# A change to a kernel

A Trainium2 kernel in raw Bass. Each change is traced through the code before it is run; then its result is given, and at the end why.

## The kernel

This version passes the check below. Parts that the changes do not touch are left out, as marked.

~~~python
import concourse.bass as bass
from concourse import mybir
from contextlib import ExitStack
F32 = mybir.dt.float32
F32R = mybir.dt.float32r
F16 = mybir.dt.float16
I32 = mybir.dt.int32
U32 = mybir.dt.uint32
ALU = mybir.AluOpType
ACT = mybir.ActivationFunctionType
AX = mybir.AxisListType
class Tally:
    def __init__(self, sem):
        self.sem, self.n, self.off = sem, 0, 0
    def mark(self, ins):
        ins.then_inc(self.sem, 1)
        self.n += 1
        return self.n + self.off
    def now(self):
        return self.n + self.off
def program(nc, x, src, dst, rel, ln_w, w_rel, w_root, conv_b, wo, rw, rb, w1, b1, w2, b2, sw1, sb1, sw2, sb2, out):
    N, D = x.shape
    E = src.shape[0]
    R, _, F = w_rel.shape
    NE, _, HID = w1.shape
    NS = sw1.shape[0]
    NX = NE + NS
    P = 128
    T = -(-N // P)
    rows = [min(P, N - t * P) for t in range(T)]
    KD = D // P
    KH = HID // P
    NP = 628
    NL = NP // 2
    CE = 125
    CG = 4
# ... lines 37 to 51 stand in the diff
    DH = D // 2
    TOPK = 2
    NT = (TOPK * N + NE * (P - 1)) // P
# ... lines 55 to 58 left out
    with ctx:
        def sb(name, shape, dt=F32):
            return ctx.enter_context(nc.sbuf_tensor(name, shape, dt))
        def sem(name):
            return ctx.enter_context(nc.semaphore(name))
        xt = sb("xt", [P, 2, KD, NP], F32R)
        y_acc = sb("y_acc", [P, T, D])
        ident = sb("ident", [P, P])
        W_REL, W_ROOT, W_O = R * KD * F, KD * F, KF * D
        UNIT = KD * HID
# ... lines 69 to 97 left out
        big = sb("big", [P, max(T * R * ND, 6 * D)])
        h0 = [big[:, i * D:(i + 1) * D] for i in range(2)]
        xn = [big[:, (2 + i) * D:(3 + i) * D] for i in range(2)]
        dst_i, rel_i = (big[0:G, 5 * D + i * EG:5 * D + (i + 1) * EG].bitcast(I32) for i in range(2))
        assert 5 * D + 2 * EG <= big.shape[1]
        lnw_row = big[:, 4 * D:5 * D]
        a_t = big[:, 0:T * R * ND].rearrange("p (s r d) -> p s r d", s=T, r=R)
# ... lines 105 to 108 left out
        SLOT = KD * F
        raw = sb("raw", [P, 2 * SLOT])
        slot = [raw[:, i * SLOT:(i + 1) * SLOT] for i in range(2)]
# ... lines 112 to 115 left out
        sw2_raw = sb("sw2_raw", [P, UNIT])[:, :]
        h_in_at = D + 2 * HID + T * (P + NT)
        h_in = [tile[:, h_in_at + i * HID:h_in_at + (i + 1) * HID] for i in range(2)]
        assert h_in_at + 2 * HID <= KF * D
        xrow = nc.dram_tensor("xrow", [N, D], F32).ap()
        yrow = nc.dram_tensor("yrow", [NT * P, D], F32).ap()
        HF = F + 2
        h_at = {0: SLOT - 2 * R * HF, 1: SLOT - R * HF, 2: 0, 3: SLOT, 4: SLOT + R * HF}
# ... lines 124 to 149 stand in the diff
        rb_row = sb("rb_row", [P, NE])
        b1_rows = sb("b1_rows", [NS * KH, P])
        b1_t = sb("b1_t", [P, NS * KH])
        b1_sb = sb("b1_sb", [NE, HID])
        b1_tile = sb("b1_tile", [P, KH, NT])
        zeros = sb("zeros", [1, 512], F16)
        st = sb("st", [P, 2, 6])
        mv = sb("mv", [P, T, 2])
        rstd = sb("rstd", [P, T])
        minus_half = sb("minus_half", [P, 1])
        rstd_1 = sb("rstd_1", [P, T])
# ... lines 161 to 173 stand in the diff
        top = sb("top", [P, T, 8])
        top_i = sb("top_i", [P, T, 8], U32)
        top_f = sb("top_f", [P, T, 2])
# ... lines 177 to 187 left out
        before = sb("before", [P, P], F16)
        iota_p = sb("iota_p", [P, P], F16)
        iota_t = sb("iota_t", [P, NT])
        ones_f = sb("ones_f", [P, NT])
# ... lines 192 to 213 left out
        ps = [ctx.enter_context(nc.psum_tensor(f"ps{i}", [P, 2, 512], F32)) for i in range(4)]
# ... lines 215 to 220 left out
        s_small = sem("s_small")
# ... lines 222 to 230 left out
        s_const = sem("s_const")
        s_hi = sem("s_hi")
        s_lo = sem("s_lo")
        s_v = sem("s_v")
# ... lines 235 to 243 stand in the diff
        s_rms = sem("s_rms")
        s_h0 = sem("s_h0")
        s_xh = sem("s_xh")
        s_n = sem("s_n")
# ... lines 248 to 258 stand in the diff
        s_hs = sem("s_hs")
        s_agg = sem("s_agg")
# ... lines 261 to 269 left out
        s_rw = sem("s_rw")
# ... lines 271 to 320 left out
        def _(sp):
# ... lines 322 to 345 left out
            for part in range(3):
                sp.dma_start(b2_raw[part * B_GAP:part * B_GAP + NE, :], b2).then_inc(s_b2, 16)
                sp.dma_start(b2_raw[part * B_GAP + NE:part * B_GAP + NX, :], sb2).then_inc(s_b2, 16)
            def keep_x3(t):
                sp.wait_ge(s_x3, t + 1)
                for at, n in row_parts(rows[t]):
                    sp.dma_start(xrow[t * P + at:t * P + at + n, :], x3[t % 2][at:at + n, :]).then_inc(s_x3d[t % 2], 16)
# ... lines 353 to 372 left out
            def load_first_w2(e):
                sp.wait_ge(s_lo, U_SW1 + NS - e)
                sp.dma_start(slot[e][:, 0:UNIT].rearrange("p (k n) -> p k n", k=KH), w2v[e]).then_inc(s_sp[e], 16)
# ... lines 376 to 385 left out
            for i in range(NT):
# ... lines 387 to 391 left out
                sp.dma_start(big[:, bass.ds(ring * UNIT, UNIT)].rearrange("p (k n) -> p k n", k=KD),
                             w1v[bass.ds(e, 1)].rearrange("e p k n -> (e p) k n"), cond=new).then_inc(s_w1[i % 2], 16)
                if i >= 2:
                    sp.wait_ge(r_w2lo, i - 1)
                sp.dma_start(raw[:, bass.ds(ring * SLOT, UNIT)].rearrange("p (k n) -> p k n", k=KH),
                             w2v[bass.ds(e, 1)].rearrange("e p k n -> (e p) k n"), cond=new).then_inc(s_w2[i % 2], 16)
                if i == 7:
                    load_sw2(1)
            for t in range(T):
                sp.wait_ge(f_acc, 4 * t + 4)
# ... lines 402 to 408 stand in the diff
                     (kf2(slot[1], KD), rel_hl[0][:, 1], rel_hl[1][:, 1]),
                     (kf2(slot[0], KD), root_hl[0], root_hl[1]),
                     (wo_raw[0], wo_hl[0][0:FK, 0:2], wo_hl[1][0:FK, 0:2]),
                     (wo_raw[1], wo_hl[0][0:frows[2], 2], wo_hl[1][0:frows[2], 2])]
        def unit_lo(eng, n):
# ... lines 414 to 443 stand in the diff
            k.mark(pool.memset(xt[:, :, :, N:NP].bitcast(F32), 0.0))
            k.mark(pool.memset(gate[:, :, :], 0.0))
            k.mark(pool.memset(minus_half[:, :], -0.5))
            k.mark(pool.memset(ones_h[:, :], 1.0))
            k.mark(pool.memset(ones_f[:, :], 1.0))
            k.mark(pool.memset(before[:, :], 1.0))
            k.mark(pool.iota(iota_p[:, :], [[1, P]], base=0, channel_multiplier=0,
                             allow_small_or_imprecise_dtypes=True))
            k.mark(pool.iota(iota_t[:, :], [[1, NT]], base=0, channel_multiplier=0,
                             allow_small_or_imprecise_dtypes=True))
            k.mark(pool.iota(token[:, :], [[P, T]], base=0, channel_multiplier=1,
                             allow_small_or_imprecise_dtypes=True))
# ... lines 456 to 462 stand in the diff
            k.mark(pool.affine_select(out=ident[:, :], in_=ident[:, :], compare_op=ALU.not_equal, fill=1.0,
                                      base=0, pattern=[[-1, P]], channel_multiplier=1))
            assert k.n == N_CONST
            own = Tally(s_p)
            pool.wait_ge(s_const, N_CONST)
            def row_scale(t, n):
# ... lines 469 to 477 left out
                pool.tensor_scalar(nmr[0:r, t:t + 1], mv[0:r, t, 0:1], rstd[0:r, t:t + 1], -1.0,
                                   ALU.mult, ALU.mult).then_inc(s_ln, 1)
            row_scale(0, 0)
            for t in range(T):
# ... lines 482 to 485 left out
                own.mark(pool.tensor_scalar(rms[0:r, t:t + 1], sumsq[0:r, t:t + 1], 1.0 / D, 1e-6,
                                            ALU.mult, ALU.add))
# ... lines 488 to 493 stand in the diff
            for t in range(T):
# ... lines 495 to 501 stand in the diff
                pool.tensor_scalar(y_acc[0:r, t, :], y_acc[0:r, t, :], rstd_1[0:r, t:t + 1], nmr[0:r, t:t + 1],
                                   ALU.mult, ALU.add).then_inc(s_xh, 1)
# ... lines 504 to 517 left out
            for k in range(2 * T):
# ... lines 519 to 521 left out
                pool.indirect_dma_start(cg[k % NCG], None, yrow, bass.IndirectOffsetOnAxis(at_i[:, j, t:t + 1], 0)) \
                    .then_inc(s_cg[k % NCG], 16)
        def unit_views(e, second):
            return (kf2(sw2_raw, KH), *sw2_hl[e]) if second else (kf2(slot[1 - e][:, 0:UNIT], KD), *sw1_hl[e])
# ... lines 526 to 537 stand in the diff
            return bank[:, 0, 0:F], [[(0, bank[:, 1, 0:F + 1])],
                                     [(0, bank[:, 1, F + 1:512]), (cut, bank[:, 0, F:2 * F + 1 - cut])]]
# ... lines 540 to 544 left out
        def _(act):
            v = Tally(s_a)
            for to, frm in ((dst_i, dst), (rel_i, rel), (src_i, src)):
                act.dma_start(to, frm.rearrange("(p e) -> p e", e=EG)).then_inc(s_edge, 16)
            act.dma_start(b1_rows[:, :], sb1.rearrange("e (m p) -> (e m) p", p=P)).then_inc(s_b1, 16)
            act.dma_start(b1_sb[:, :], b1).then_inc(s_b1, 16)
            def split_rows(t, n):
                act.wait_ge(s_xr, n + 1)
                act.activation(xt[:, 0, :, t * P:t * P + rows[t]],
                               ps_rows(n)[:, :, 0:rows[t]], ACT.Copy).then_inc(s_xhi, 1)
            def unit_hi(n):
                raw_v, hi_v, _ = gnn_units[n]
                if n < 3:
                    act.wait_ge(s_raw[n % 2], 16 * (n // 2 + 1))
                else:
                    act.wait_ge(s_wo[n - 3], 16 * (1 if n == 3 else len(row_parts(frows[2]))))
                    act.wait_ge(s_h, T)
                act.activation(hi_v, raw_v, ACT.Copy).then_inc(s_hi, 1)
            def h_out(t):
                act.wait_ge(s_h, t + 1)
                act.wait_ge(s_lo, 3)
                act.activation(h_rel[t][0:rows[t], :, 0:F], ps[h_bank(t)][0:rows[t], :, 0:F], ACT.Copy).then_inc(s_hs, 1)
            for s in range(T + 1):
                if s < T:
                    t, r = s, rows[s]
                    act.wait_ge(s_ln, t + 1)
                    if t >= 2:
                        act.wait_ge(s_xr, t - 1)
                        act.wait_ge(s_n, t - 1)
                    v.mark(act.activation(h0[t % 2][0:r, :], y_acc[0:r, t, :], ACT.Identity,
                                          bias=nmr[0:r, t:t + 1], scale=rstd[0:r, t:t + 1]))
                    act.wait_ge(s_a, v.n)
                    act.activation(xn[t % 2][0:r, :], h0[t % 2][0:r, :], ACT.Square,
                                   accum_out=sumsq[0:r, t:t + 1]).then_inc(s_h0, 1)
                if s == 1:
                    unit_hi(0)
                if s >= 1:
# ... lines 582 to 629 stand in the diff
                    act.wait_ge(s_sw2, 16 * (e + 1))
                else:
                    act.wait_ge(s_raw[1 - e], 16 * (2 + (e == 1)))
                act.activation(hi_v, raw_v, ACT.Copy).then_inc(s_hi, 1)
            def rows_out(t):
                r = rows[t]
                act.wait_ge(s_ln, T + t + 1)
                if t >= 2:
                    act.wait_ge(s_xr, T + t - 1)
                    act.wait_ge(s_x3d[t % 2], 16 * (t // 2))
                act.activation(x3[t % 2][0:r, :], y_acc[0:r, t, :], ACT.Identity,
                               bias=nmr[0:r, t:t + 1], scale=rstd[0:r, t:t + 1]).then_inc(s_x3, 1)
# ... lines 642 to 668 left out
            act.activation(g_t.rearrange("p (a n) -> p a n", a=2), ps[0][0:2 * NE, :, 0:NL],
                           ACT.Copy).then_inc(s_gts, 1)
            act.wait_ge(s_gd, 1)
            act.activation(ge[:, :], gd[:, :], ACT.Exp).then_inc(s_ge, 1)
            def hidden(q):
                act.wait_ge(f_h, q + 1)
                if q < 2:
                    act.wait_ge(s_x3d[q], 16 * sum(len(row_parts(rows[t])) for t in range(q, T, 2)))
                    act.wait_ge(s_xr, 2 * T)
                else:
                    act.wait_ge(f_lo, q - 1)
                act.activation(g_sb[q % 2].rearrange("p (a n) -> p a n", a=2), hidden_bank(q)[:, :, 0:NL],
                               ACT.Gelu, bias=b1_t[:, q:q + 1]).then_inc(f_g, 1)
            def hidden_hi(q):
                act.wait_ge(f_m, q + 1)
                act.activation(ht_hl[0][:, q, :], g_sb[q % 2], ACT.Copy).then_inc(f_hi, 1)
# ... lines 685 to 690 left out
            def tile_gelu(i):
# ... lines 692 to 696 left out
                for m in range(KH):
                    ins = act.activation(h_act[i % 2][:, m, :], ps[3][:, i % 2, m * P:(m + 1) * P], ACT.Gelu,
                                         bias=b1_tile[:, m, i:i + 1])
# ... lines 700 to 706 left out
            def w2_hi(i, ring):
# ... lines 708 to 710 left out
                act.activation(w2_hl[i % 2][0], raw[:, bass.ds(ring * SLOT, UNIT)].rearrange("p (k n) -> p k n", k=KH),
                               ACT.Copy).then_inc(r_w2hi, 1)
# ... lines 713 to 728 left out
            for i in range(NT):
# ... lines 730 to 739 left out
                if i == 5:
                    act.wait_ge(s_b2, 96)
                    act.activation(b2_hl, b2_raw, ACT.Copy).then_inc(s_b2hi, 1)
        @block.vector
        def _(dve):
            v = Tally(s_v)
            def step(ins):
                v.mark(ins)
                dve.wait_ge(s_v, v.n)
            dve.wait_ge(s_const, N_CONST)
# ... lines 750 to 757 left out
            def split_rows_lo(t, n):
                dve.wait_ge(s_xhi, n + 1)
# ... lines 760 to 788 stand in the diff
                    stats(s + 1, s + 1, s_x[s + 1], 16 * len(row_parts(rows[s + 1])))
                if s in (3, 4):
                    unit_lo(dve, s - 3)
                t = s - 1
                if 0 <= t < T:
# ... lines 794 to 797 left out
                    dve.scalar_tensor_tensor(xn[t % 2][0:r, :], h0[t % 2][0:r, :], rms[0:r, t:t + 1],
                                             lnw_row[0:r, :], ALU.mult, ALU.mult).then_inc(s_n, 1)
                t = s - 2
# ... lines 801 to 830 stand in the diff
            def split_lo(e, second):
                raw_v, hi_v, lo_v = unit_views(e, second)
                dve.wait_ge(s_hi, (U_SW2 if second else U_SW1) + e + 1)
                dve.tensor_tensor(lo_v, raw_v, hi_v.bitcast(F32), ALU.subtract).then_inc(s_lo, 1)
            dve.wait_ge(s_convb, 16)
            for s in range(T + 2):
                t = s - 1
                if 0 <= t < T:
                    dve.wait_ge(s_yhi, t + 1)
                    for k in range(KF):
                        f, r = frows[k], rows[t]
                        ins = dve.tensor_tensor(yt_hl[1][0:f, k, 0:r], ps[2 + t % 2][0:f, 1, k * P:k * P + r],
# ... lines 843 to 849 left out
                if s < T:
# ... lines 851 to 868 left out
                    dve.scalar_tensor_tensor(z_sb[0:r, :], e_sb[0:r, :], -1.0, z_sb[0:r, :],
                                             ALU.add, ALU.add).then_inc(s_y, 1)
                t = s - 1
                if 0 <= t < T:
# ... lines 873 to 875 left out
                    dve.tensor_tensor(y_acc[0:r, t, :], y_acc[0:r, t, :],
                                      ps[0][0:r, :, :].rearrange("p a n -> p (a n)"), ALU.add).then_inc(s_x2, 1)
# ... lines 878 to 923 left out
            for j in range(2):
                ins = dve.tensor_tensor(hot_hi[:, j * T:(j + 1) * T, :], hot_hi[:, j * T:(j + 1) * T, :],
# ... lines 926 to 1005 left out
            for i in range(NT):
# ... lines 1007 to 1014 left out
                if i == 5:
                    dve.wait_ge(s_b2hi, 1)
                    dve.tensor_tensor(b2_hl[2 * B_GAP:KB], b2_raw[2 * B_GAP:KB, :], b2_hl[2 * B_GAP:KB].bitcast(F32),
                                      ALU.subtract).then_inc(s_b2lo, 1)
            dve.wait_ge(s_wt, 1)
            dve.tensor_copy(w_t[:, 0:N], ps[1][0:KB, :, :].rearrange("p a n -> p (a n)")[:, 0:N]).then_inc(s_wts, 1)
            def add_routed(k):
# ... lines 1022 to 1025 left out
                dve.scalar_tensor_tensor(y_acc[0:r, t, :], cg[k % NCG][0:r, :], pr[0:r, j, t:t + 1], y_acc[0:r, t, :],
                                         ALU.mult, ALU.add).then_inc(f_acc, 1)
            def add_block(b):
# ... lines 1029 to 1031 left out
                dve.tensor_tensor(y_acc[0:rows[t], t, h * DH:(h + 1) * DH], y_acc[0:rows[t], t, h * DH:(h + 1) * DH],
                                  ps[2 + b % 4 // 2][0:rows[t], b % 2, :], ALU.add).then_inc(f_acc, 1)
# ... lines 1034 to 1037 left out
        def _(pe):
            def hilo(out_ap, parts, start=True, stop=True):
                n = 3 * len(parts)
                k = 0
                for (lh, ll), (rh, rl) in parts:
                    for a, b in ((lh, rh), (lh, rl), (ll, rh)):
# ... lines 1044 to 1061 stand in the diff
                pe.wait_ge(ready, t + 1)
                if n >= 2:
                    pe.wait_ge(s_xlo, n - 1 if n < T else n)
                for k in range(KD):
                    ins = pe.transpose(ps_rows(n)[:, k, 0:rows[t]], source[t % 2][0:rows[t], k * P:(k + 1) * P],
                                       ident[0:rows[t], 0:rows[t]])
# ... lines 1068 to 1077 stand in the diff
                            [((xt[:, 0, k, cols], xt[:, 1, k, cols]), (rel_hl[0][:, r, k], rel_hl[1][:, r, k]))
# ... lines 1079 to 1090 stand in the diff
                    for r in range(R):
# ... lines 1092 to 1101 stand in the diff
                    ins = hilo(ps[h_bank(t)][0:rows[t], r, 0:F],
                               [((xt[:, 0, k, cols], xt[:, 1, k, cols]), (rel_hl[0][:, r, k], rel_hl[1][:, r, k]))],
# ... lines 1104 to 1141 stand in the diff
                cols = slice(t * P, t * P + rows[t])
                return hilo(agg_views(t)[0], [((xt[:, 0, k, cols], xt[:, 1, k, cols]), (root_hl[0][:, k], root_hl[1][:, k]))
                                       for k in range(KD)], start=whole, stop=whole)
            def aggregate(t, r, tiles, start=True, stop=True):
                cols = slice(t * P, t * P + rows[t])
# ... lines 1147 to 1169 left out
            def gates(a):
                for k in range(KD):
                    for n in range(2):
                        ins = pe.matmul(ps[0][0:2 * NE, a, 0:NL], rw_hl[:, k, :, :].rearrange("p a e -> p (a e)"),
                                        xt[:, n, k, a * NL:(a + 1) * NL],
                                        start=(k == 0 and n == 0), stop=(k == KD - 1 and n == 1))
                return ins
            def up_half(e, m, a):
                return hilo(hidden_bank(KH * e + m)[:, a, 0:NL],
                            [((sw1_hl[e][0][:, k, m * P:(m + 1) * P], sw1_hl[e][1][:, k, m * P:(m + 1) * P]),
# ... lines 1180 to 1191 stand in the diff
                if s >= 2:
                    rows_t(x3, s_x3, s - 2, T + s - 2)
                aggregate(s, 1, slot0 + slot1).then_inc(s_agg, 1)
# ... lines 1195 to 1220 left out
            pe.wait_ge(s_rw, 2)
# ... lines 1222 to 1234 left out
            for t in range(T + 1):
                o = ps[1][:, 1, t * NE:(t + 1) * NE]
                last = min(t, T - 1)
# ... lines 1238 to 1341 left out
def kernel(**inputs):
# ... lines 1343 to 1347 left out
    for name in INS:
        a = np.ascontiguousarray(inputs[name])
        arrays[f"in_{name}"] = a
        args.append(nc.dram_tensor(f"in_{name}", a.shape, mybir.dt.from_np(a.dtype), kind="ExternalInput").ap())
# ... lines 1352 to 1354 left out
~~~

## The check

Each version is built for the chip and then run in the instruction-level simulator with its race detector on. The run must end, and the outputs must be finite and agree with the reference within bounds. A version can fail by a data race, a semaphore race, a deadlock, NaN or inf, wrong values, a read of memory that it has not written, or a refusal by the build. The simulator fills memory that was never written with NaN and refuses most reads of bytes that still belong to an earlier tile. The race detector takes semaphore waits and drains, with what follows from them, as order. Queue order serves between TensorE's matmuls and transposes, except in the row-tile case below; on another engine it does not order a compute instruction's write after an earlier compute instruction's read, whatever the distance. It also counts as data races, when nothing orders them, two engines on one PSUM bank and 32-partition quadrant, reads included; two matmuls from different row tiles of one tiling mode into one bank and quadrant; and two Pool instructions in which different Q7 cores both read or both write the same 16 partitions, the cores being counted from each operand's start partition. A wait on an engine's compute instruction covers its earlier compute instructions. Most reads of SBUF or PSUM bytes last written under another tensor's name are refused, padding included.

## Change 1, to the kernel above

~~~diff
--- before.py
+++ after.py
@@ -37,15 +37,12 @@
     EG = CG * CE
     G = E // EG
     assert G * EG == E
-    H_PARTS = 4
-    assert H_PARTS <= G
-    KEYS = R * N
-    WK = 126
-    WD = WK // R
-    NW = -(-KEYS // WK)
-    ND = NW * WD
-    assert NW * WK <= 2048
-    NSRC = T * P
+    assert G <= P
+    WD = 20
+    ND = N + WD
+    NW = -(-N // WD)
+    NM = T * R * WD
+    assert NM <= 512 and NW * WD <= ND and P <= 256 and NM < 2048
     FK = 96
     KF = -(-F // FK)
     frows = [min(FK, F - k * FK) for k in range(KF)]
@@ -124,26 +121,31 @@
         assert T == len(h_at) and 3 * R * HF <= SLOT and SLOT - 2 * R * HF >= D
         h_rel = [raw[:, h_at[t]:h_at[t] + R * HF].rearrange("p (r f) -> p r f", r=R) for t in range(T)]
         work = sb("work", [P, 2 * D])
-        src_i = work[0:G, 0:EG].bitcast(I32)
-        key_f = work[0:G, EG:2 * EG]
-        src_f = work[0:G, 2 * EG:3 * EG]
-        hot_at = CG * WK // 2
-        key_hot = work[0:CE, 0:hot_at].bitcast(F16).rearrange("p (c k) -> p c k", c=CG)
-        src_hot = [work[0:CE, hot_at + c * NSRC // 2:hot_at + (c + 1) * NSRC // 2].bitcast(F16) for c in range(CG)]
-        dif_at = hot_at + CG * NSRC // 2
-        key_dif = work[0:CE, dif_at:dif_at + CG * WK // 2].bitcast(F16).rearrange("p (c k) -> p c k", c=CG)
-        assert dif_at + CG * WK // 2 <= 2 * D
+        dst_f, lo_f, hr_f = (work[0:G, i * EG:(i + 1) * EG] for i in range(3))
+        hi_i = work[0:G, 3 * EG:4 * EG].bitcast(I32)
+        src_i = sw2_raw[0:G, 0:EG].bitcast(I32)
+        N_SH, N_MH = 8, 5
+        src_hot = [sw2_raw[0:CE, i * P * CG // 2:(i + 1) * P * CG // 2].bitcast(F16)
+                   .rearrange("p (k c) -> p k c", c=CG) for i in range(N_SH)]
+        key_hot = [work[0:CE, i * NM * CG // 2:(i + 1) * NM * CG // 2].bitcast(F16)
+                   .rearrange("p (k c) -> p k c", c=CG) for i in range(N_MH)]
+        assert N_SH * P * CG // 2 <= UNIT and N_MH * NM * CG // 2 <= 2 * D
         x3 = [work[:, i * D:(i + 1) * D] for i in range(2)]
         y_out = [work[:, i * D:(i + 1) * D] for i in range(2)]
         g_sb = [work[:, i * NP:(i + 1) * NP] for i in range(2)]
         late = sb("late", [P, D])
-        iota = late[:, 0:NW * WK // 2].bitcast(F16)
+        iota_s = late[:, 0:P * CG // 2].bitcast(F16).rearrange("p (k c) -> p k c", c=CG)
+        iota_m = late[:, P * CG // 2:(P + NM) * CG // 2].bitcast(F16).rearrange("p (k c) -> p k c", c=CG)
         b2_raw = late[0:KB, :]
         mid = sb("mid", [P, 3 * F])
         z_sb, m_sb, e_sb = (mid[:, i * F:(i + 1) * F] for i in range(3))
         g_t = mid[0:2 * NE, 0:NP]
-        key_t = mid[0:CE, 0:CG * G].rearrange("p (j g) -> p j g", j=CG)
-        src_t = mid[0:CE, CG * G:2 * CG * G].rearrange("p (j g) -> p j g", j=CG)
+        EC = CG * G
+        lo_t = mid[0:CE, 0:EC // 2].bitcast(F16).rearrange("p (g c) -> p g c", c=CG)
+        v_t = mid[0:CE, EC // 2:EC].bitcast(F16).rearrange("p (g c) -> p g c", c=CG)
+        hr_t, far_t, off_t, in_t = (mid[0:CE, (1 + i) * EC:(2 + i) * EC].rearrange("p (g c) -> p g c", c=CG)
+                                    for i in range(4))
+        assert 5 * EC <= 3 * F
         bias_row = sb("bias_row", [P, F])
         rw_sb = sb("rw_sb", [P, KD, NE])
         rw_hl = sb("rw_hl", [P, KD, 2, NE], F32R)
@@ -161,13 +163,16 @@
         nmr = sb("nmr", [P, T])
         sumsq = sb("sumsq", [P, T])
         rms = sb("rms", [P, T])
-        kmm = sb("kmm", [G, 2])
-        kmm_b = sb("kmm_b", [G, 2, NW])
-        first_key = sb("first_key", [NW, 1])
-        last_key = sb("last_key", [NW, 1])
-        down, up, act_a, act_b = (late[0:NW, D - (i + 1) * G:D - i * G] for i in range(4))
-        rng = sb("rng", [NW, 4])
-        win = sb("win", [1, 2 * NW], I32)
+        ends = sb("ends", [G, 2])
+        d0_rows = sb("d0_rows", [G, P])
+        over = sb("over", [G, 1])
+        d0_b = sb("d0_b", [CE, G])
+        d0_i = sb("d0_i", [1, G], I32)
+        far_n = sb("far_n", [1, 2], I32)
+        far_f = sb("far_f", [1, 2])
+        w_base = sb("w_base", [CE, 1])
+        far_d, far_m, far_u = (sb(f"far_{n}", [CE, CG]) for n in "dmu")
+        far_v = sb("far_v", [CE, CG], F16)
         cnt = sb("cnt", [P, R])
         inv = sb("inv", [P, R])
         gate = sb("gate", [P, T, NE])
@@ -235,9 +240,8 @@
         s_a = sem("s_a")
         s_kf = sem("s_kf")
         s_kt = sem("s_kt")
-        s_rng = sem("s_rng")
-        s_rt = sem("s_rt")
-        s_win = sem("s_win")
+        s_grp = sem("s_groups")
+        s_az = sem("s_azero")
         s_ln = sem("s_ln")
         s_p = sem("s_p")
         s_mv = sem("s_mv")
@@ -248,11 +252,13 @@
         s_xr = sem("s_xr")
         s_xhi = sem("s_xhi")
         s_xlo = sem("s_xlo")
-        s_hot = [sem(f"s_hot{u}") for u in range(2)]
-        s_used = [sem(f"s_used{u}") for u in range(2)]
-        s_dif = [sem(f"s_dif{u}") for u in range(2)]
-        s_eq = [sem(f"s_eq{u}") for u in range(2)]
-        s_c = sem("s_c")
+        s_hot = sem("s_hot")
+        s_cnt = sem("s_counted")
+        s_add = sem("s_added")
+        s_fh = sem("s_farhot")
+        s_fc = sem("s_farcount")
+        s_fw = sem("s_farwindow")
+        s_far = sem("s_far")
         s_ones = sem("s_ones")
         s_at = sem("s_at")
         s_h = sem("s_h")
@@ -402,7 +408,7 @@
                 for at, n in row_parts(rows[t]):
                     sp.dma_start(out[t * P + at:t * P + at + n, :], y_acc[at:at + n, t, :]).then_inc(s_out, 16)
             sp.wait_ge(s_out, 16 * sum(len(row_parts(r)) for r in rows))
-        N_CONST = 21
+        N_CONST = 19
         def kf2(v, n):
             return v.rearrange("p (k n) -> p k n", k=n)
         gnn_units = [(kf2(slot[0], KD), rel_hl[0][:, 0], rel_hl[1][:, 0]),
@@ -414,30 +420,18 @@
             raw_v, hi_v, lo_v = gnn_units[n]
             eng.wait_ge(s_hi, n + 1)
             eng.tensor_tensor(lo_v, raw_v, hi_v.bitcast(F32), ALU.subtract).then_inc(s_lo, 1)
-        def next_regs(eng, w, window=None, needs_first=True):
-            if w + 1 == NW:
-                return None
-            first = eng.value_load(win[0:1, w + 1:w + 2], min_val=0, max_val=G - H_PARTS) if needs_first else None
-            number = eng.value_load(win[0:1, NW + w + 1:NW + w + 2], min_val=H_PARTS, max_val=G)
-            return first, number, 0 if window is None else window[2] + window[1]
-        def group_of(first, j):
-            return nc.s_assert_within(
-                first + j, 0, G - 1, skip_runtime_bounds_check_because=
-                "first + number is the end of the window's range, at most G whatever the keys are")
+        def far_loops(eng):
+            return (eng.value_load(far_n[0:1, 0:1], min_val=1, max_val=NW),
+                    eng.value_load(far_n[0:1, 1:2], min_val=1, max_val=G))
         @block.gpsimd
         def _(pool):
             k = Tally(s_const)
             k.mark(pool.memset(ident[:, :], 0.0))
-            k.mark(pool.iota(iota, [[1, NW * WK]], base=0, channel_multiplier=0,
+            k.mark(pool.iota(iota_s, [[1, P], [0, CG]], base=0, channel_multiplier=0,
                              allow_small_or_imprecise_dtypes=True))
-            k.mark(pool.iota(first_key[:, :], [[0, 1]], base=0, channel_multiplier=WK,
+            k.mark(pool.iota(iota_m, [[1, NM], [0, CG]], base=1, channel_multiplier=0,
                              allow_small_or_imprecise_dtypes=True))
-            k.mark(pool.iota(last_key[:, :], [[0, 1]], base=WK - 1, channel_multiplier=WK,
-                             allow_small_or_imprecise_dtypes=True))
-            k.mark(pool.iota(down, [[-1, G]], base=G, channel_multiplier=0,
-                             allow_small_or_imprecise_dtypes=True))
-            k.mark(pool.iota(up, [[1, G]], base=1, channel_multiplier=0,
-                             allow_small_or_imprecise_dtypes=True))
+            k.mark(pool.memset(w_base[:, :], -float(WD)))
             k.mark(pool.iota(e_idx[:, :], [[1, NE]], base=0, channel_multiplier=0,
                              allow_small_or_imprecise_dtypes=True))
             k.mark(pool.memset(zeros[:, :], 0.0))
@@ -456,7 +450,7 @@
             k.mark(pool.iota(e_row[:, :], [[0, 1]], base=0, channel_multiplier=1,
                              allow_small_or_imprecise_dtypes=True))
             k.mark(pool.memset(w_sb[:, :, :], 0.0))
-            pool.wait_ge(s_const, 14)
+            pool.wait_ge(s_const, 12)
             k.mark(pool.affine_select(out=before[:, :], in_=before[:, :], compare_op=ALU.is_ge, fill=0.0,
                                       base=-1, pattern=[[1, P]], channel_multiplier=-1))
             pool.wait_ge(s_const, 1)
@@ -488,6 +482,16 @@
                 pool.wait_ge(s_p, own.n)
                 pool.tensor_tensor(rms[0:r, t:t + 1], rms[0:r, t:t + 1], minus_half[0:r, :],
                                    ALU.pow).then_inc(s_rms, 1)
+            last = (T - 1) % 2
+            pool.wait_ge(s_kt, 1)
+            pool.memset(big[:, 5 * D:], 0.0).then_inc(s_az, 1)
+            pool.wait_ge(s_n, T - 1)
+            pool.memset(h0[1 - last], 0.0).then_inc(s_az, 1)
+            pool.wait_ge(s_xr, T - 1)
+            pool.memset(xn[1 - last], 0.0).then_inc(s_az, 1)
+            pool.wait_ge(s_xr, T)
+            for v in (h0[last], xn[last], lnw_row):
+                pool.memset(v, 0.0).then_inc(s_az, 1)
             pool.wait_ge(s_lo, 2)
             unit_lo(pool, 2)
             pool.wait_ge(s_lo, 3)
@@ -495,7 +499,7 @@
                 pool.memset(h_rel[t][:, :, F:HF], 1.0).then_inc(s_ones, 1)
             for n in range(3, NG):
                 unit_lo(pool, n)
-            pool.wait_ge(s_c, NW)
+            pool.wait_ge(s_at, 1)
             pool.memset(late[:, :], 0.0).then_inc(s_z, 1)
             for t in range(T):
                 r = rows[t]
@@ -526,12 +530,10 @@
         def h_bank(t):
             return 3 - t % 2
         h_steps = [(t, r, k) for t in range(2, T) for r in range(R) for k in range(KD)]
-        h_slots = H_PARTS * (NW - 2)
-        def steps_of(slot):
-            return h_steps[len(h_steps) * slot // h_slots:len(h_steps) * (slot + 1) // h_slots]
-        def tiles_done(w):
-            return [t for part in range(H_PARTS) for t, r, k in steps_of(H_PARTS * (w - 1) + part)
-                    if (r, k) == (R - 1, KD - 1)] if 1 <= w <= NW - 2 else []
+        def steps_of(g):
+            return h_steps[len(h_steps) * g // G:len(h_steps) * (g + 1) // G]
+        def count_bank(n):
+            return ps[n % 4 // 2][:, n % 2, 0:NM]
         def agg_views(t):
             bank = ps[2 + t % 2][0:rows[t]]
             cut = 512 - (F + 1)
@@ -582,48 +584,15 @@
                     split_rows(s - 1, s - 1)
                 if s in (1, 4):
                     unit_hi(1 + s // 4)
-                if s == T - 1:
-                    act.wait_ge(s_win, 1)
-                    window_next = next_regs(act, -1)
                 if s == 2:
                     act.wait_ge(s_bt, 1)
                     act.activation(b1_t[:, :], ps[2][:, 1, 0:NS * KH], ACT.Copy).then_inc(s_b1t, 1)
-            act.wait_ge(s_n, T)
-            def window_difs(w, window):
-                first, number, before = window
-                with act.Fori(0, number) as j:
-                    group = group_of(first, j)
-                    for h in range(2):
-                        act.wait_ge(s_eq[h], before + j + 1)
-                        for c in (2 * h, 2 * h + 1):
-                            ins = act.activation(key_dif[:, c, :], iota[0:CE, w * WK:(w + 1) * WK], ACT.Identity,
-                                                 bias=key_t[:, c, bass.ds(group, 1)], scale=-1.0)
-                        ins.then_inc(s_dif[h], 1)
-            def window_out(w):
-                u = w % 2
-                act.wait_ge(s_c, w + 1)
-                act.activation(a_t[:, 0:T - 1, :, w * WD:(w + 1) * WD],
-                               ps[u][:, 0, 0:(T - 1) * WK].rearrange("p (s d r) -> p s r d", s=T - 1, r=R),
-                               ACT.Copy)
-                act.activation(a_t[:, T - 1, :, w * WD:(w + 1) * WD],
-                               ps[u][:, 1, 0:WK].rearrange("p (d r) -> p r d", r=R), ACT.Copy).then_inc(s_at, 1)
-                for t in tiles_done(w):
-                    h_out(t)
-            for w in range(NW):
-                window, window_next = window_next, next_regs(act, w, window_next)
-                window_difs(w, window)
-                if w == 0:
-                    h_out(0)
-                    h_out(1)
-                else:
-                    window_out(w - 1)
-                if w == NW - 1:
-                    unit_hi(3)
-                    unit_hi(4)
-                if w == NW - 2:
-                    act.wait_ge(s_small, 32)
-                    act.activation(rw_hl[:, :, 0, :], rw_sb[:, :, :], ACT.Copy).then_inc(s_rw, 1)
-            window_out(NW - 1)
+            for t in range(T):
+                h_out(t)
+            act.wait_ge(s_small, 32)
+            act.activation(rw_hl[:, :, 0, :], rw_sb[:, :, :], ACT.Copy).then_inc(s_rw, 1)
+            unit_hi(3)
+            unit_hi(4)
             def split_hi(e, second):
                 raw_v, hi_v, _ = unit_views(e, second)
                 if second:
@@ -760,29 +729,36 @@
                 cols = slice(t * P, t * P + rows[t])
                 dve.tensor_tensor(xt[:, 1, :, cols], ps_rows(n)[:, :, 0:rows[t]],
                                   xt[:, 0, :, cols].bitcast(F32), ALU.subtract).then_inc(s_xlo, 1)
-            def ranges():
+            def groups():
                 dve.wait_ge(s_kt, 1)
-                dve.tensor_copy(key_t, ps[2][0:CE, 0, 0:CG * G].rearrange("p (j g) -> p j g", j=CG))
-                step(dve.tensor_copy(src_t, ps[2][0:CE, 0, CG * G:2 * CG * G].rearrange("p (j g) -> p j g", j=CG)))
-                kmin, kmax = ps[3][0:NW, 0, 0:G], ps[3][0:NW, 0, G:2 * G]
-                step(dve.tensor_scalar(act_a, kmax, first_key[:, :], None, ALU.is_ge))
-                step(dve.scalar_tensor_tensor(act_a, kmin, last_key[:, :], act_a, ALU.is_le, ALU.mult))
-                step(dve.tensor_tensor(act_b, act_a, down, ALU.mult))
-                step(dve.tensor_tensor(act_a, act_a, up, ALU.mult))
-                step(dve.tensor_reduce(rng[:, 0:1], act_b, AX.X, ALU.max))
-                step(dve.tensor_reduce(rng[:, 1:2], act_a, AX.X, ALU.max))
-                step(dve.tensor_scalar(rng[:, 2:3], rng[:, 0:1], -1.0, float(G), ALU.mult, ALU.add))
-                step(dve.tensor_scalar(rng[:, 2:3], rng[:, 2:3], float(G - H_PARTS), None, ALU.min))
-                step(dve.tensor_tensor(rng[:, 3:4], rng[:, 1:2], rng[:, 2:3], ALU.subtract))
-                dve.tensor_scalar(rng[:, 3:4], rng[:, 3:4], float(H_PARTS), None, ALU.max).then_inc(s_rng, 1)
+                parts = [ps[2][0:CE, 0, n * EC:(n + 1) * EC].rearrange("p (c g) -> p g c", c=CG) for n in range(3)]
+                dst_p, lo_p, hr_p = parts
+                d0_v = d0_b[:, :].rearrange("p (g a) -> p g a", a=1).to_broadcast([CE, G, CG])
+                v.mark(dve.tensor_copy(d0_b[:, :], ps[3][0:CE, 0, 0:G]))
+                v.mark(dve.tensor_copy(hr_t, hr_p))
+                step(dve.tensor_scalar(far_f[:, :], ps[3][0:1, 0, G:G + 2], 1.0, None, ALU.min))
+                v.mark(dve.tensor_scalar(far_n[:, 0:1], far_f[:, 0:1], float(NW - 1), 1.0, ALU.mult, ALU.add))
+                v.mark(dve.tensor_scalar(far_n[:, 1:2], far_f[:, 1:2], float(G - 1), 1.0, ALU.mult, ALU.add))
+                v.mark(dve.tensor_copy(d0_i[:, :], d0_b[0:1, :]))
+                v.mark(dve.tensor_copy(lo_t, lo_p))
+                step(dve.tensor_tensor(off_t, dst_p, d0_v, ALU.subtract))
+                v.mark(dve.tensor_scalar(in_t, off_t, float(WD), None, ALU.is_ge))
+                step(dve.scalar_tensor_tensor(hr_t, hr_t, float(WD), off_t, ALU.mult, ALU.add))
+                v.mark(dve.scalar_tensor_tensor(far_t, dst_p, 1e3, in_t, ALU.add, ALU.mult))
+                step(dve.tensor_scalar(in_t, off_t, float(WD), None, ALU.is_lt))
+                v.mark(dve.tensor_scalar(far_t, far_t, -1e3, None, ALU.add))
+                step(dve.scalar_tensor_tensor(v_t, hr_t, 1.0, in_t, ALU.add, ALU.mult))
+                dve.tensor_tensor(hr_t, hr_t, off_t, ALU.subtract).then_inc(s_grp, 1)
             stats(0, 0, s_x[0], 16)
             dve.wait_ge(s_edge, 48)
-            step(dve.scalar_tensor_tensor(key_f, dst_i, float(R), rel_i, ALU.mult, ALU.add))
-            step(dve.tensor_copy(src_f, src_i))
-            step(dve.tensor_reduce(kmm[:, 0:1], key_f, AX.X, ALU.min))
-            step(dve.tensor_reduce(kmm[:, 1:2], key_f, AX.X, ALU.max))
-            dve.tensor_copy(kmm_b[:, :, :], kmm[:, :].rearrange("p (a b) -> p a b", b=1)
-                            .to_broadcast([G, 2, NW])).then_inc(s_kf, 1)
+            v.mark(dve.tensor_copy(dst_f, dst_i))
+            step(dve.tensor_scalar(hi_i, src_i, 7, None, ALU.arith_shift_right))
+            v.mark(dve.scalar_tensor_tensor(lo_f, hi_i, -float(P), src_i, ALU.mult, ALU.add))
+            v.mark(dve.scalar_tensor_tensor(hr_f, hi_i, float(R), rel_i, ALU.mult, ALU.add))
+            v.mark(dve.tensor_reduce(ends[:, 0:1], dst_f, AX.X, ALU.min))
+            step(dve.tensor_reduce(ends[:, 1:2], dst_f, AX.X, ALU.max))
+            v.mark(dve.scalar_tensor_tensor(over[:, :], ends[:, 0:1], float(WD), ends[:, 1:2], ALU.add, ALU.is_le))
+            dve.tensor_copy(d0_rows[:, :], ends[:, 0:1].to_broadcast([G, P])).then_inc(s_kf, 1)
             stats(1, 1, s_x[1], 16)
             for s in range(1, T + 2):
                 if s + 1 < T:
@@ -801,30 +777,56 @@
                 if 0 <= t < T:
                     split_rows_lo(t, t)
                 if s == 1:
-                    ranges()
-                if s == T - 1:
-                    dve.wait_ge(s_win, 1)
-                    window_next = next_regs(dve, -1)
-                if s == 2:
-                    dve.wait_ge(s_rt, 1)
-                    dve.tensor_copy(win[:, :], ps[3][0:1, 1, 0:2 * NW]).then_inc(s_win, 1)
-            def window_hots(window):
-                first, number, before = window
-                with dve.Fori(0, number) as j:
-                    group = group_of(first, j)
-                    for h in range(2):
-                        dve.wait_ge(s_used[h], before + j + 1)
-                        cs = slice(2 * h, 2 * h + 2)
-                        dve.wait_ge(s_dif[h], before + j + 1)
-                        dve.tensor_scalar(key_hot[:, cs, :], key_dif[:, cs, :], 0.0, None,
-                                          ALU.is_equal).then_inc(s_eq[h], 1)
-                        for c in (2 * h, 2 * h + 1):
-                            ins = dve.tensor_scalar(src_hot[c], iota[0:CE, 0:NSRC],
-                                                    src_t[:, c, bass.ds(group, 1)], None, ALU.is_equal)
-                        ins.then_inc(s_hot[h], 1)
-            for w in range(NW):
-                window, window_next = window_next, next_regs(dve, w, window_next)
-                window_hots(window)
+                    groups()
+            def hots(n, lo, key):
+                dve.tensor_tensor(src_hot[n % N_SH], iota_s[0:CE],
+                                  lo.rearrange("p (a c) -> p a c", a=1).to_broadcast([CE, P, CG]), ALU.is_equal)
+                return dve.tensor_tensor(key_hot[n % N_MH], iota_m[0:CE],
+                                         key.rearrange("p (a c) -> p a c", a=1).to_broadcast([CE, NM, CG]), ALU.is_equal)
+            def add_counts(n, at):
+                part = a_t[:, :, :, bass.ds(at, WD)]
+                return dve.tensor_tensor(part, part, count_bank(n).rearrange("p (s r d) -> p s r d", s=T, r=R), ALU.add)
+            def first_dst(g):
+                return dve.value_load(d0_i[0:1, g:g + 1], min_val=0, max_val=N - 1)
+            def add_group(g, at):
+                dve.wait_ge(s_cnt, g + 1)
+                if g == 0:
+                    dve.wait_ge(s_az, 6)
+                else:
+                    dve.wait_ge(s_add, g)
+                add_counts(g, at).then_inc(s_add, 1)
+            LAG = 2
+            dve.wait_ge(s_grp, 1)
+            starts = []
+            for g in range(G + LAG):
+                if g < G:
+                    hots(g, lo_t[:, g, :], v_t[:, g, :]).then_inc(s_hot, 1)
+                    starts.append(first_dst(g))
+                if g >= LAG:
+                    add_group(g - LAG, starts[g - LAG])
+            windows, members = far_loops(dve)
+            dve.wait_ge(s_add, G)
+            FAR_OPS = 6
+            with dve.Fori(0, windows) as w:
+                dve.tensor_scalar(w_base[:, :], w_base[:, :], float(WD), None, ALU.add).then_inc(s_fw, 1)
+                with dve.Fori(0, members) as g:
+                    dve.wait_ge(s_fw, w + 1)
+                    done = (w * G + g) * FAR_OPS
+                    far, hr = (t[:, bass.ds(g, 1), :].rearrange("p a c -> p (a c)") for t in (far_t, hr_t))
+                    dve.tensor_scalar(far_d[:, :], far, w_base[:, :], None, ALU.subtract).then_inc(s_far, 1)
+                    dve.wait_ge(s_far, done + 1)
+                    dve.tensor_scalar(far_m[:, :], far_d[:, :], 0.0, None, ALU.is_ge).then_inc(s_far, 1)
+                    dve.scalar_tensor_tensor(far_u[:, :], far_d[:, :], 1.0, hr, ALU.add, ALU.add).then_inc(s_far, 1)
+                    dve.wait_ge(s_far, done + 3)
+                    dve.scalar_tensor_tensor(far_m[:, :], far_d[:, :], float(WD), far_m[:, :],
+                                             ALU.is_lt, ALU.mult).then_inc(s_far, 1)
+                    dve.wait_ge(s_far, done + 4)
+                    dve.tensor_tensor(far_v[:, :], far_u[:, :], far_m[:, :], ALU.mult).then_inc(s_far, 1)
+                    dve.wait_ge(s_far, done + 5)
+                    hots(G, lo_t[:, bass.ds(g, 1), :].rearrange("p a c -> p (a c)"), far_v[:, :]).then_inc(s_fh, 1)
+                    dve.wait_ge(s_fc, w * G + g + 1)
+                    add_counts(G, w * WD).then_inc(s_far, 1)
+            dve.memset(far_u[:, :], 0.0).then_inc(s_at, 1)
             dve.wait_ge(s_rw, 1)
             dve.tensor_tensor(rw_hl[:, :, 1, :], rw_sb[:, :, :], rw_hl[:, :, 0, :].bitcast(F32),
                               ALU.subtract).then_inc(s_rw, 1)
@@ -1044,18 +1046,14 @@
                         ins = pe.matmul(out_ap, a, b, start=start and k == 0, stop=stop and k == n - 1)
                         k += 1
                 return ins
-            for used in (*s_used, *s_eq):
-                pe.sem_inc(used, 1)
             pe.wait_ge(s_const, N_CONST)
             pe.wait_ge(s_kf, 1)
-            for n, v in enumerate((key_f, src_f)):
+            for n, v in enumerate((dst_f, lo_f, hr_f)):
                 for j in range(CG):
                     c = (CG * n + j) * G
                     pe.transpose(ps[2][0:CE, 0, c:c + G], v[:, j * CE:(j + 1) * CE], ident[0:G, 0:G])
-            for n in range(2):
-                ins = pe.matmul(ps[3][0:NW, 0, n * G:(n + 1) * G], kmm_b[:, n, :], ident[0:G, 0:G],
-                                start=True, stop=True)
-            ins.then_inc(s_kt, 1)
+            pe.matmul(ps[3][:, 0, 0:G], d0_rows[:, :], ident[0:G, 0:G], start=True, stop=True)
+            pe.matmul(ps[3][0:1, 0, G:G + 2], over[:, :], ones_f[0:G, 0:2], start=True, stop=True).then_inc(s_kt, 1)
             pe.wait_ge(s_b1, 32)
             pe.transpose(ps[2][:, 1, 0:NS * KH], b1_rows[:, :], ident[0:NS * KH, 0:NS * KH]).then_inc(s_bt, 1)
             def rows_t(source, ready, t, n):
@@ -1068,10 +1066,6 @@
                 ins.then_inc(s_xr, 1)
             for t in range(2):
                 rows_t(xn, s_n, t, t)
-            pe.wait_ge(s_rng, 1)
-            pe.matmul(ps[3][0:1, 1, 0:NW], rng[:, 2:3], ident[0:NW, 0:NW], start=True, stop=True)
-            pe.matmul(ps[3][0:1, 1, NW:2 * NW], rng[:, 3:4], ident[0:NW, 0:NW],
-                      start=True, stop=True).then_inc(s_rt, 1)
             def project(t, r):
                 cols = slice(t * P, t * P + rows[t])
                 return hilo(ps[h_bank(t)][0:rows[t], r, 0:F],
@@ -1079,12 +1073,10 @@
                              for k in range(KD)])
             for t in range(2, T):
                 rows_t(xn, s_n, t, t)
-                if t == T - 1:
-                    window_next = next_regs(pe, -1, None, False)
                 if t >= 3:
                     pe.wait_ge(s_xlo, t - 2)
                     if t == 3:
-                        pe.wait_ge(s_win, 1)
+                        pe.wait_ge(s_grp, 1)
                         pe.wait_ge(s_lo, R)
                     else:
                         pe.wait_ge(s_b1t, 1)
@@ -1092,10 +1084,8 @@
                         ins = project(t - 3, r)
                     ins.then_inc(s_h, 1)
             pe.wait_ge(s_xlo, T)
-            def h_part(w, part):
-                if not 1 <= w <= NW - 2:
-                    return
-                for t, r, k in steps_of(H_PARTS * (w - 1) + part):
+            def project_steps(g):
+                for t, r, k in steps_of(g):
                     if r == 0 and k == 0:
                         pe.wait_ge(s_hs, t - 1)
                     cols = slice(t * P, t * P + rows[t])
@@ -1104,38 +1094,23 @@
                                start=k == 0, stop=k == KD - 1)
                     if r == R - 1 and k == KD - 1:
                         ins.then_inc(s_h, 1)
-            def window_counts(w, window):
-                first, number, before = window
-                u = w % 2
-                if w >= 2:
-                    pe.wait_ge(s_at, w - 1)
-                full, last = ps[u][:, 0, 0:(T - 1) * WK], ps[u][:, 1, 0:WK]
-                for o in (full, last):
-                    pe.matmul(o, zeros[:, 0:P], zeros[:, 0:o.shape[1]], start=True, stop=False)
-                def group(j):
-                    for h in range(2):
-                        pe.wait_ge(s_hot[h], before + j + 1)
-                        for c in (2 * h, 2 * h + 1):
-                            for s in range(T):
-                                o = full[:, s * WK:(s + 1) * WK] if s < T - 1 else last
-                                ins = pe.matmul(o, src_hot[c][:, s * P:(s + 1) * P], key_hot[:, c, :],
-                                                start=False, stop=False)
-                        ins.then_inc(s_used[h], 1)
-                at = 0
-                for part in range(H_PARTS):
-                    end = number * (part + 1) // H_PARTS if part + 1 < H_PARTS else number
-                    with pe.Fori(at, end) as j:
-                        group(j)
-                    if part + 1 < H_PARTS:
-                        h_part(w, part)
-                    at = end
-                for o in (full, last):
-                    ins = pe.matmul(o, zeros[:, 0:P], zeros[:, 0:o.shape[1]], start=False, stop=True)
-                ins.then_inc(s_c, 1)
-            for w in range(NW):
-                window, window_next = window_next, next_regs(pe, w, window_next, False)
-                window_counts(w, window)
-                h_part(w, H_PARTS - 1)
+            def count(n):
+                for c in range(CG):
+                    ins = pe.matmul(count_bank(n), src_hot[n % N_SH][:, :, c], key_hot[n % N_MH][:, :, c],
+                                    start=c == 0, stop=c == CG - 1)
+                return ins
+            for g in range(G):
+                pe.wait_ge(s_hot, g + 1)
+                if g >= 4:
+                    pe.wait_ge(s_add, g - 3)
+                count(g).then_inc(s_cnt, 1)
+                project_steps(g)
+            def count_far():
+                windows, members = far_loops(pe)
+                with pe.Fori(0, windows) as w:
+                    with pe.Fori(0, members) as g:
+                        pe.wait_ge(s_fh, w * G + g + 1)
+                        count(G).then_inc(s_fc, 1)
             def root(t, whole=True):
                 if t >= 2:
                     pe.wait_ge(s_ylo, t - 1)
@@ -1180,12 +1155,16 @@
                               (xt[:, 0, k, a * NL:(a + 1) * NL], xt[:, 1, k, a * NL:(a + 1) * NL]))
                              for k in range(KD)])
             pe.wait_ge(s_lo, 3)
-            pe.wait_ge(s_at, NW)
-            pe.wait_ge(s_hs, T)
-            pe.wait_ge(s_ones, T)
             slot0, slot1 = (0, 1, 2), (3, 4)
             for s in range(T - 1):
+                if s == 0:
+                    pe.wait_ge(s_hs, T - 1)
                 root(s)
+                if s == 0:
+                    count_far()
+                    pe.wait_ge(s_at, 1)
+                    pe.wait_ge(s_hs, T)
+                    pe.wait_ge(s_ones, T)
                 aggregate(s, 0, slot0 + slot1)
                 if s >= 1:
                     elu_t(s - 1)
~~~

### Trace

1. Hunks in order.
 - Constants: `WD = 20`, `ND = N + WD`, `NM = T * R * WD`; the key-window constants go.
 - Views: `dst_f, lo_f, hr_f, hi_i` and `key_hot` in `work`; `src_i` and `src_hot` in `sw2_raw`; `iota_s`, `iota_m` in `late`; `lo_t, v_t, hr_t, far_t, off_t, in_t` in `mid`.
 - Small tiles: `ends`, `d0_*`, `over`, `far_*`, `w_base` replace `kmm`, `rng`, `win` and others.
 - Semaphores: `s_grp, s_az, s_hot, s_cnt, s_add, s_fh, s_fc, s_fw, s_far` replace `s_rng, s_rt, s_win, s_used, s_dif, s_eq, s_c`.
 - `N_CONST` 21 to 19; Pool constants change and the `before` wait goes from 14 to 12.
 - Pool zeroes `a_t` in six memsets and waits `s_at` 1 before clearing `late`.
 - `count_bank` in `ps[0]`, `ps[1]`; `steps_of` per group.
 - ACT loses the window work and its `s_n` wait.
 - DVE: `groups()`, edge preparation, hot/add loop, far loop.
 - PE: new transposes, per-group counts, `count_far`, moved waits.

2. Sizes. `gnn_units` holds rel 0, rel 1 and root, and `ps[h_bank(t)][..., r, ...]` has two banks, so R = 2. `h_at` has five entries, so T = 5. NM = 200, and `ps[0]` flattened onto a D-wide row gives D = 1024. `key_hot` needs 5·200·4/2 = 2000 of 2048 floats; the four EG = 500 views also need 2000. `late` needs (128+200)·2 = 656 of 1024. `big` grows by under 1 KiB per partition. Integers in the change's F16 views reach only 200. `key_hot` and the F16 range close by the asserts, the four EG views and `late` by these counts.

3. Constants. Five iotas leave and three instructions arrive: 21 − 2 = 19. Counting ident, iota_s, iota_m, w_base, e_idx, zeros, xt, gate, minus_half, ones_h, ones_f, before puts `before` at 12. Both numbers agree.

4. Zeroing of `a_t` over live rows. `big[:, 5*D:]` follows `s_kt`, which follows `s_kf`, which DVE marks after reading `dst_i` and `rel_i`. With `last = 0`, `h0[1]` waits `s_n` 4 (t = 1 and 3 consumed) and `xn[1]` waits `s_xr` 4. The other three wait `s_xr` 5, which follows the fifth `s_n`. The increments are 1+1+1+3 = 6, and `dve.wait_ge(s_az, 6)` precedes the first add. Closed.

5. Edge preparation on DVE. `dst_f` is marked, then `step(... hi_i ...)` waits for both. `lo_f`, `hr_f` and the minimum are marked, and the step on the maximum waits for all. `over` and `d0_rows` then read completed `ends`. No bytes are rewritten after an unordered read. PE takes them after `s_kf`. Closed.

6. PE preparation. Nine data sets no longer apply: three operands of CG transposes fill 12G columns of `ps[2]` bank 0. Since 20G ≤ 3F and KF = 3 gives F ≤ 288, G ≤ 43; only G = 43 would pass 512, and E is not printed. The two matmuls into `ps[3]` bank 0 use disjoint columns and neither accumulates afterwards; the Trainium skill's PSUM page says `first_mm` clears bits, not data. Closed.

7. `groups()`, one instruction at a time. Does every same-engine hazard have a wait?
 - `d0_b`, `hr_t` and `far_f`: the step on `far_f` waits for all three.
 - `far_n`, `d0_i`, `lo_t`, then `step(... off_t ...)`: inputs complete, all waited.
 - `v.mark(dve.tensor_scalar(in_t, off_t, float(WD), None, ALU.is_ge))`, then the step on `hr_t` waits for `in_t` too.
 - `v.mark(dve.scalar_tensor_tensor(far_t, dst_p, 1e3, in_t, ALU.add, ALU.mult))` reads `in_t` and only marks.
 - `step(dve.tensor_scalar(in_t, off_t, float(WD), None, ALU.is_lt))` writes the same `in_t` bytes. The wait of `step` comes after this instruction, not before it.
 So a write follows a read of identical bytes on DVE with no wait between. `v.mark` is only `then_inc`; nothing waits for that increment until after the writer is issued.

8. Does something else order that pair? Both sit adjacent in one engine's stream, with no semaphore and no drain between them. The check states that outside TensorE, queue order does not order a compute instruction's write after an earlier compute instruction's read, whatever the distance. The Trainium skill's VectorE page describes a pipeline flush between ops, but calls it a start-to-start gap and not a data-visibility fence. The pair runs on every execution, at `s == 1`. The suspicion stands: a data race on `mid`.

9. Rest of `groups()`. The in-place `far_t - 1e3` follows a wait. `v_t` reads the second `in_t` after its step, and the last `hr_t` write follows the step that reads `hr_t`. Only `in_t` is open.

10. Hot/add loop. At g, DVE has already waited `s_cnt` g − 2 in the preceding `add_group(g - 3)`, so `key_hot[g % 5]`, last used by g − 5, and `src_hot[g % 8]` are free. PE waits `s_add` g − 3 before reusing the bank of g − 4. For g = 0..3 the banks are free after `s_xlo` T. Each add waits the previous `s_add`. Closed.

11. Far loop. Six `s_far` increments per trip match `FAR_OPS`; `done + 1` of the next trip covers the previous add, and `s_fh` follows it, so PE cannot overwrite bank G%4 early. `far_n` is (1, 1) or (NW, G), so `w * G + g` counts hold. Non-member edges have `far_t = -1000`, giving key 0, which `iota_m` starting at 1 never matches. Closed.

12. Projections and ACT. `steps_of` spreads 48 steps over G groups, and `s_h` reaches 5. `h_out(0)` needs `s_lo` 3 from Pool, which needs `s_xr` 5, reached before the group loop. No cycle shows. The moved `s_hs` T − 1 wait covers `ps[2]` before `root(0)`.

13. `sw2_raw` now holds `src_i` and `src_hot`, and is later filled by `load_sw2(0)`. The lines of that load are left out, so nothing is concluded there. Left-out uses of removed semaphores are likewise unseen.

14. Weighing. No printed operand is plainly illegal, and no wait cycle appears. The certain fault is the unordered rewrite of `in_t` after the `far_t` instruction reads it; it is met early, on every schedule. The numbers might come out right, but the race detector should refuse the pair first. The forecast is a data race.

Verdict before the run: it fails with a data race (chance of passing: 9 in 100).

### Result

The version failed with a data race.

~~~text
RaceCondition: Single-core race (core 0)
WRITE(mid) without proper synchronization with prior op READ(mid) which is DVE instruction #29, but this WRITE is only synchronized with DVE instructions through #28.
Prior Instruction I-1971 : DVE TensorScalarPtr wait:S[s_v]>=23 out=[dt.float32@mid_set+320:[[858, 125], [1, 160]]] in=[dt.float32@ps2_set:[[1024, 125], [1, 40], [40, 4]], 1000, dt.float32@mid_set+640:[[858, 125], [1, 160]]] op0=AluOpType.add reverse0=False op1=AluOpType.mult reverse1=False apply_transpose=False is_tensor_scalar_addr=False is_scalar_tensor_tensor=True is_tensor_tensor_scan=False negate_second_output=False  update:S[s_v]++1
Current Instruction I-1972 : DVE TensorScalarPtr out=[dt.float32@mid_set+640:[[858, 125], [1, 160]]] in=[dt.float32@mid_set+480:[[858, 125], [1, 160]], 20] op0=AluOpType.is_lt reverse0=False op1=AluOpType.bypass reverse1=False apply_transpose=False is_tensor_scalar_addr=False is_scalar_tensor_tensor=False is_tensor_tensor_scan=False negate_second_output=False  update:S[s_v]++1
~~~

## Trying a fix

Step 7 found it: I-1971 writes `far_t` (`mid_set+320`) and reads `in_t` (`mid_set+640`) as DVE instruction #29; I-1972 rewrites `in_t`, synchronized only through #28. A wait must separate them; `step` on `far_t` supplies it. No other printed pair shows the slip.

~~~diff
--- before.py
+++ after.py
@@ -745,5 +745,5 @@
                 v.mark(dve.tensor_scalar(in_t, off_t, float(WD), None, ALU.is_ge))
                 step(dve.scalar_tensor_tensor(hr_t, hr_t, float(WD), off_t, ALU.mult, ALU.add))
-                v.mark(dve.scalar_tensor_tensor(far_t, dst_p, 1e3, in_t, ALU.add, ALU.mult))
+                step(dve.scalar_tensor_tensor(far_t, dst_p, 1e3, in_t, ALU.add, ALU.mult))
                 step(dve.tensor_scalar(in_t, off_t, float(WD), None, ALU.is_lt))
                 v.mark(dve.tensor_scalar(far_t, far_t, -1e3, None, ALU.add))
~~~

`step` makes the same single increment of `s_v` and then waits for it, so the read of `in_t` is complete before the `is_lt` write. Counts, space and values stay as they were, and no cycle can arise from waiting on an already issued instruction. The risk is a later fault that this early stop hid, above all around `sw2_raw`, whose reload is left out. A pass is likelier than not. Chance of passing: 80 in 100.

The patched version passed the check.

The run confirms the cause: with only the `far_t` line changed, the check passes, though the patched version was not run on a chip. The patch cures the fault; all that it adds is one wait between that instruction and the `is_lt` one. "A wait must separate them" is too strong: the check also takes a drain, and a second scratch view would remove the shared bytes. No further printed place needs mending.

## Why change 1 failed

The deciding rule is the check's: outside TensorE, queue order does not order a compute instruction's write after an earlier compute instruction's read, whatever the distance. Before the change, the last rewrite of the scratch view `act_a` in `ranges()` followed a `step` on the instruction that had read it to write `act_b`.

Chip harm is unclear. The Trainium skill's VectorE page measures stale same-engine reads after writes; the pair here is a write after a read.

The trace in hindsight. The forecast of a data race was right. Steps 7 and 8 decided it.

Step 6 is false in "Nine data sets no longer apply": the old loop transposed two operands, eight transposes at `CG` = 4, and the new one three, twelve. Its doubt about G closes: the message's `[1, 40]` gives G = 40, so 12G = 480 columns, under 512.

Step 10's "the banks are free after `s_xlo` T" rests on `ps_rows`, whose definition is left out, and step 13 left `sw2_raw` and the left-out uses of removed semaphores open. The passing run of the patched version settles these for the simulator.

To carry over. When a chain on an engine other than TensorE reuses a scratch view, as `in_t` is reused here for a second mask, check that a wait or a drain covering its last reader comes before the rewriting instruction is issued; a helper that waits after issuing protects only what follows.
